# Selective state-space scan over context, gated, normalized, with SwiGLU feed-forward

A Trainium2 kernel in raw Bass, and a series of changes to it. Each change is traced through the code, then its result is given.

The kernel handles eight units, four batches of two 256-token halves, and each unit runs eight slots of two scan states. TensorE does the projections, transposes and feed-forward matmuls, ScalarE the activations and decays, VectorE the scans, convolutions and gating, and GpSimd the scaling by C, the pair sums and the reciprocal square roots. While unit `u` scans, the engines prepare unit `u + 1` and run the norm and feed-forward of earlier units; the preparation and the norm share the two `ps_misc` banks. Every engine issues its own queue in program order, and counted semaphores order the sharing between queues and, where it is needed, within a queue. The feed-forward's gate and up weights are split into a high part kept in SBUF and a low part stored to `low_parts` in DRAM and streamed back through `wlow`.

## The inputs

The reference program's inputs, by name, type and shape:

~~~text
x: float32 [4, 512, 512]
ctx_1024: float32 [4, 512, 256]
L0_xattn_in_proj_w: float32 [512, 256]
L0_xattn_conv_w: float32 [512, 4]
L0_xattn_conv_b: float32 [512]
L0_xattn_x_proj_w: float32 [48, 512]
L0_xattn_dt_proj_w: float32 [512, 16]
L0_xattn_dt_proj_b: float32 [512]
L0_xattn_A_log: float32 [512, 16]
L0_xattn_D: float32 [512]
L0_ffn_w_gate: float32 [2048, 512]
L0_ffn_w_up: float32 [2048, 512]
L0_ffn_w_down: float32 [512, 2048]
~~~

## The kernel

This version passes the check below.

~~~python
from contextlib import ExitStack
import numpy as np
import concourse.bass as bass
from concourse import mybir
P = 128
BATCH, SEQ, DIM = 4, 512, 512
CTX = 256
CHAN = 512
NST = 16
TAPS = 4
RANK = 16
HID = 2048
EPS = 1e-5
L = 256
HALVES = SEQ // L
UNITS = BATCH * HALVES
ET = CHAN // P
CT = CTX // P
DT = DIM // P
TT = L // P
HT = HID // P
SLOTS = 8
LAG = 2
XBUF = 4
GU = 2 * DT * P
EARLY = 8
F32 = mybir.dt.float32
F32R = mybir.dt.float32r
ALU = mybir.AluOpType
ACT = mybir.ActivationFunctionType
def wait(eng, sem, count):
    if not isinstance(count, int) or count > 0:
        eng.wait_ge(sem, count)
def build(nc, ctx_t, x, w_in, conv_w, conv_b, w_x, w_dt, dt_b, a_log, d_skip, w_gu, w_down, out):
    x_chan = x.rearrange("b (e p) t -> b p e t", p=P)
    x_tok = x.rearrange("b (h t p) d -> (b h) p t d", p=P, t=TT)
    out_tok = out.rearrange("b (h t p) d -> (b h) p t d", p=P, t=TT)
    low_parts = nc.dram_tensor("low_parts", (HT, P, GU), F32, kind="Internal").ap()
    bc_rows = nc.dram_tensor("bc_rows", (UNITS, 2, NST, L), F32, kind="Internal").ap()
    with ExitStack() as stack:
        def sb(name, shape, dtype=F32):
            return stack.enter_context(nc.sbuf_tensor(name, shape, dtype))
        def sem(name):
            return stack.enter_context(nc.semaphore(name))
        whigh = sb("whigh", [P, HT, GU], F32R)
        wlow = [sb(f"wlow{i}", [P, GU], F32R) for i in range(2)]
        wd = sb("wd", [P, HID // P, DIM])
        win = sb("win", [P, CT, CHAN])
        wx = sb("wx", [P, ET, RANK + 2 * NST])
        wdt = sb("wdt", [RANK, CHAN])
        cw = sb("cw", [P, ET, TAPS])
        cb = sb("cb", [P, ET])
        dtb = sb("dtb", [P, ET])
        decay = sb("decay", [P, ET, NST])
        dhalf = sb("dhalf", [P, ET])
        ident = sb("ident", [P, P])
        neghalf = sb("neghalf", [P, ET])
        epsilon = sb("epsilon", [P, ET])
        ctxs = sb("ctxs", [P, CT, L])
        xch = sb("xch", [P, ET, DIM])
        xin = sb("xin", [P, ET, TAPS - 1 + L])
        nohead = sb("nohead", [P, ET, TAPS - 1])
        u2 = sb("u2", [P, ET, L])
        tmp = sb("tmp", [P, ET, L])
        zs = sb("zs", [P, ET, L])
        xdbl = sb("xdbl", [RANK + 2 * NST, L])
        delta = [sb(f"delta{h}", [P, ET, L]) for h in range(2)]
        du = [sb(f"du{h}", [P, ET, L]) for h in range(2)]
        gate = [sb(f"gate{h}", [P, ET, L]) for h in range(2)]
        acc = [sb(f"acc{h}", [P, ET, L]) for h in range(2)]
        x2 = [sb(f"x2{h}", [P, TT, DIM]) for h in range(2)]
        st = [sb(f"st{i}", [P, ET, L]) for i in range(XBUF)]
        pair = sb("pair", [P, ET, L])
        carry = sb("carry", [P, ET, NST])
        first = sb("first", [P, ET, NST])
        passed = sb("passed", [P, ET, NST])
        bc = [sb(f"bc{i}", [P, 2, 2, L]) for i in range(2)]
        xhigh = sb("xhigh", [P, DT, L], F32R)
        xlow = sb("xlow", [P, DT, L], F32R)
        th = [sb(f"th{i}", [P, L]) for i in range(2)]
        gu = [sb(f"gu{i}", [P, L]) for i in range(2)]
        waiter = sb("waiter", [P, 1])
        zst = sb("zst", [P, ET, 6])
        zmv = sb("zmv", [P, ET, 2])
        zr = sb("zr", [P, ET])
        znb = sb("znb", [P, ET])
        yst = sb("yst", [P, TT, 6])
        ymv = sb("ymv", [P, TT, 2])
        yr = sb("yr", [P, TT])
        ynb = sb("ynb", [P, TT])
        ps_gu = [stack.enter_context(nc.psum_tensor(f"ps_gu{i}", [P, 2 * L], F32)) for i in range(2)]
        ps_da = [stack.enter_context(nc.psum_tensor(f"ps_da{i}", [P, 2, L], F32)) for i in range(2)]
        ps_down = [stack.enter_context(nc.psum_tensor(f"ps_down{i}", [P, DIM], F32)) for i in range(TT)]
        ps_misc = [stack.enter_context(nc.psum_tensor(f"ps_misc{i}", [P, 2 * L], F32)) for i in range(2)]
        small_loaded = sem("small_loaded")
        raw_loaded = [sem(f"raw_loaded{i}") for i in range(2)]
        high_made = sem("high_made")
        low_made = sem("low_made")
        low_stored = [sem(f"low_stored{i}") for i in range(2)]
        wlow_loaded = [sem(f"wlow_loaded{i}") for i in range(2)]
        wd_loaded = sem("wd_loaded")
        ctx_loaded = sem("ctx_loaded")
        xch_loaded = sem("xch_loaded")
        x2_loaded = [sem(f"x2_loaded{h}") for h in range(2)]
        rows_stored = sem("rows_stored")
        bc_loaded = [sem(f"bc_loaded{i}") for i in range(2)]
        out_stored = sem("out_stored")
        consts_made = sem("consts_made")
        decay_made = sem("decay_made")
        zeros_made = sem("zeros_made")
        proj_done = sem("proj_done")
        xdbl_done = sem("xdbl_done")
        dt_done = sem("dt_done")
        yt_done = sem("yt_done")
        xht_done = sem("xht_done")
        gateup_done = sem("gateup_done")
        down_done = sem("down_done")
        xin_ready = sem("xin_ready")
        head_ready = sem("head_ready")
        uth_ready = sem("uth_ready")
        xdbl_ready = sem("xdbl_ready")
        dt_read = sem("dt_read")
        soft_step = sem("soft_step")
        z_ready = sem("z_ready")
        zth_ready = sem("zth_ready")
        acc_started = sem("acc_started")
        decays_ready = sem("decays_ready")
        first_ready = sem("first_ready")
        xh_ready = sem("xh_ready")
        xht_ready = sem("xht_ready")
        tanh_ready = sem("tanh_ready")
        conv_started = sem("conv_started")
        conv_step = sem("conv_step")
        rstd_step = sem("rstd_step")
        yrstd_step = sem("yrstd_step")
        scaled = sem("scaled")
        paired = sem("paired")
        u_ready = sem("u_ready")
        delta_ready = sem("delta_ready")
        du_ready = sem("du_ready")
        stats_step = sem("stats_step")
        znb_ready = sem("znb_ready")
        zgate_ready = sem("zgate_ready")
        first_made = sem("first_made")
        passed_on = sem("passed_on")
        input_ready = sem("input_ready")
        seeded = sem("seeded")
        scanned = sem("scanned")
        saved = sem("saved")
        added = sem("added")
        yg_ready = sem("yg_ready")
        x2_ready = sem("x2_ready")
        ystats_step = sem("ystats_step")
        ynb_ready = sem("ynb_ready")
        xlow_ready = sem("xlow_ready")
        silu_ready = sem("silu_ready")
        gu_ready = sem("gu_ready")
        out_ready = sem("out_ready")
        block = stack.enter_context(nc.Block())
        def schedule(eng, unit):
            unit(0, 0, False)
            unit(0, 1, False)
            unit(1, 0, False)
            with eng.Fori(0, BATCH - 2) as i:
                unit(i + 1, 1, True)
                unit(i + 2, 0, True)
            unit(BATCH - 1, 1, False)
            unit(BATCH, 0, False)
            unit(BATCH, 1, False)
        def parts(u, inside, jp):
            scans = inside or u < UNITS
            prepares = inside or u < UNITS - 1
            w, q = (u - 1, jp - LAG) if jp >= LAG else (u - 2, SLOTS - LAG + jp)
            feeds = inside or 0 <= w < UNITS
            return scans, prepares, (w, q) if feeds else None
        @block.sync
        def _(sp):
            def load_ctx(u):
                wait(sp, proj_done, 2 * u)
                sp.dma_start(ctxs[:], ctx_t[bass.ds(u, 1)].rearrange("o p c t -> (o p) c t")).then_inc(ctx_loaded, 16)
            def load_xch(b):
                wait(sp, z_ready, HALVES * b)
                sp.dma_start(xch[:], x_chan[bass.ds(b, 1)].rearrange("o p e t -> (o p) e t")).then_inc(xch_loaded, 16)
            def load_x2(u, h):
                if isinstance(u, int) and u < 2:
                    sp.wait_ge(low_made, HT)
                wait(sp, out_stored, 16 * (u - 1))
                sp.dma_start(x2[h][:], x_tok[bass.ds(u, 1)].rearrange("o p t d -> (o p) t d")).then_inc(x2_loaded[h], 16)
            def load_bc(u, jp):
                if jp == 0:
                    sp.wait_ge(rows_stored, 16 * (u + 1))
                wait(sp, input_ready, NST * u + 2 * (jp - 1))
                wait(sp, scaled, NST * u + 2 * (jp - 1))
                src = bc_rows[bass.ds(u, 1), :, 2 * jp:2 * jp + 2, :].rearrange("o a n t -> o a (n t)")
                sp.dma_start(bc[jp % 2][:].rearrange("p a n t -> p a (n t)"),
                             src.broadcast_to([P, 2, 2 * L])).then_inc(bc_loaded[jp % 2], 16)
            def store_rows(u):
                sp.wait_ge(xdbl_ready, u + 1)
                sp.dma_start(bc_rows[bass.ds(u, 1)].rearrange("o a n t -> (o a n) t"),
                             xdbl[RANK:, :]).then_inc(rows_stored, 16)
            def store_out(w, h):
                sp.wait_ge(out_ready, 2 * (w + 1))
                sp.dma_start(out_tok[bass.ds(w, 1)].rearrange("o p t d -> (o p) t d"), x2[h][:]).then_inc(out_stored, 16)
            def load_raw(tile):
                wait(sp, low_made, tile - 1)
                sp.dma_start(x2[tile % 2][:].rearrange("p t d -> p (t d)"), w_gu[tile]).then_inc(raw_loaded[tile % 2], 16)
            def store_low(tile):
                sp.wait_ge(low_made, tile + 1)
                sp.dma_start(low_parts[tile], wlow[tile % 2][:].bitcast(F32)).then_inc(low_stored[tile % 2], 16)
            load_ctx(0)
            for dst, src in ((win, w_in), (cw, conv_w), (cb, conv_b), (dtb, dt_b), (decay, a_log), (dhalf, d_skip),
                             (wx, w_x), (wdt, w_dt)):
                sp.dma_start(dst[:], src).then_inc(small_loaded, 16)
            load_xch(0)
            for tile in range(EARLY):
                load_raw(tile)
                if tile >= 2:
                    store_low(tile - 2)
            store_rows(0)
            load_bc(0, 0)
            load_bc(0, 1)
            def unit(b, h, inside):
                u = HALVES * b + h
                for jp in range(SLOTS):
                    scans, prepares, ffn = parts(u, inside, jp)
                    if prepares and jp == 0:
                        load_ctx(u + 1)
                        if h == 1:
                            load_xch(b + 1)
                    if scans and jp < SLOTS - 2:
                        load_bc(u, jp + 2)
                    if not inside and u == 0:
                        share = (HT - EARLY) // SLOTS
                        for tile in range(EARLY + jp * share, EARLY + (jp + 1) * share):
                            load_raw(tile)
                            store_low(tile - 2)
                        some = slice(jp * HT // SLOTS, (jp + 1) * HT // SLOTS)
                        sp.dma_start(wd[:, some, :], w_down[:, some, :]).then_inc(wd_loaded, 16)
                        if jp == SLOTS - 1:
                            store_low(HT - 2)
                            store_low(HT - 1)
                            load_x2(0, 0)
                            load_x2(1, 1)
                            for i in range(2):
                                sp.wait_ge(low_stored[0], 16 * HT // 2)
                                sp.wait_ge(low_stored[1], 16 * HT // 2)
                                sp.dma_start(wlow[i][:].bitcast(F32), low_parts[i]).then_inc(wlow_loaded[i], 16)
                    if ffn and ffn[1] == 1:
                        if inside or u >= 2:
                            store_out(u - 2, h)
                        if scans and (inside or u >= 2):
                            load_x2(u, h)
                    if prepares and jp == 4:
                        store_rows(u + 1)
                    if prepares and jp >= SLOTS - 2:
                        load_bc(u + 1, jp - (SLOTS - 2))
            schedule(sp, unit)
            store_out(UNITS - 1, (UNITS - 1) % 2)
            for i in range(2):
                sp.wait_ge(low_stored[i], 16 * HT // 2)
            sp.wait_ge(rows_stored, 16 * UNITS)
            sp.wait_ge(out_stored, 16 * UNITS)
        @block.tensor
        def _(pe):
            def project_in(u):
                pe.wait_ge(ctx_loaded, 16 * (u + 1))
                wait(pe, dt_read, 2 * u)
                wait(pe, xlow_ready, 2 * (u - 1))
                for et in range(ET):
                    for c in range(CT):
                        mm = nc.tensor.matmul(ps_misc[et // 2][:, (et % 2) * L:(et % 2 + 1) * L],
                                              win[:, c, et * P:(et + 1) * P], ctxs[:, c, :],
                                              start=(c == 0), stop=(c == CT - 1))
                    if et % 2 == 1:
                        mm.then_inc(proj_done, 1)
            def project_x(u):
                pe.wait_ge(u_ready, u + 1)
                pe.wait_ge(xin_ready, 2 * u + 1)
                for et in range(ET):
                    mm = nc.tensor.matmul(ps_misc[0][0:RANK + 2 * NST, 0:L], wx[:, et, :], u2[:, et, :],
                                          start=(et == 0), stop=(et == ET - 1))
                mm.then_inc(xdbl_done, 1)
            def project_dt(u):
                pe.wait_ge(xin_ready, 2 * u + 2)
                pe.wait_ge(xdbl_ready, u + 1)
                for et in range(ET):
                    mm = nc.tensor.matmul(ps_misc[1 - et // 2][:, (et % 2) * L:(et % 2 + 1) * L],
                                          wdt[:, et * P:(et + 1) * P], xdbl[0:RANK, :], start=True, stop=True)
                    if et % 2 == 1:
                        mm.then_inc(dt_done, 1)
            def transpose_y(u, h, prepared):
                pe.wait_ge(yg_ready, u + 1)
                pe.wait_ge(dt_read, 2 * (u + 2) if prepared else 2 * (u + 1))
                wait(pe, xlow_ready, 2 * u)
                for t in range(TT):
                    for et in range(ET):
                        mm = nc.tensor.transpose(ps_misc[t][:, et * P:(et + 1) * P], gate[h][:, et, t * P:(t + 1) * P],
                                                 ident[:])
                    mm.then_inc(yt_done, 1)
            def transpose_norm(u, h):
                rows = gate[h][:].rearrange("p e t -> p (e t)").rearrange("p (t d) -> p t d", t=TT)
                for t in range(TT):
                    pe.wait_ge(xh_ready, 2 * u + t + 1)
                    for k in range(DT):
                        mm = nc.tensor.transpose(ps_misc[t][:, k * P:(k + 1) * P], rows[:, t, k * P:(k + 1) * P],
                                                 ident[:])
                    mm.then_inc(xht_done, 1)
            def down(w, tile):
                g = HT * w + tile
                pe.wait_ge(gu_ready, g + 1)
                if tile == 0:
                    wait(pe, out_ready, 2 * w)
                for t in range(TT):
                    mm = nc.tensor.matmul(ps_down[t][:], gu[tile % 2][:, t * P:(t + 1) * P], wd[:, tile, :],
                                          start=(tile == 0), stop=(tile == HT - 1))
                mm.then_inc(down_done, 1)
            def feed(w, tile, begins):
                g = HT * w + tile
                if tile == 0:
                    if not begins:
                        down(w - 1, HT - 1)
                    pe.wait_ge(xlow_ready, 2 * (w + 1))
                wait(pe, gu_ready, g - 1)
                pe.wait_ge(wlow_loaded[tile % 2], 16 * (HT // 2 * w + tile // 2 + 1))
                for i in range(2):
                    for k in range(DT):
                        cols = slice((i * DT + k) * P, (i * DT + k + 1) * P)
                        products = ((whigh[:, tile, cols], xhigh), (whigh[:, tile, cols], xlow),
                                    (wlow[tile % 2][:, cols], xhigh))
                        for m, (weights, rows) in enumerate(products):
                            mm = nc.tensor.matmul(ps_gu[tile % 2][:, i * L:(i + 1) * L], weights, rows[:, k, :],
                                                  start=(k == 0 and m == 0), stop=(k == DT - 1 and m == 2))
                mm.then_inc(gateup_done, 1)
                if tile > 0:
                    down(w, tile - 1)
            pe.wait_ge(small_loaded, 16 * 8)
            project_in(0)
            project_x(0)
            project_dt(0)
            pe.wait_ge(consts_made, 4)
            def unit(b, h, inside):
                u = HALVES * b + h
                for jp in range(SLOTS):
                    scans, prepares, ffn = parts(u, inside, jp)
                    if ffn:
                        w, q = ffn
                        begins = not inside and w == 0
                        if begins and q == 0:
                            pe.wait_ge(high_made, HT)
                            pe.wait_ge(wd_loaded, 16 * SLOTS)
                        feed(w, 2 * q, begins)
                        feed(w, 2 * q + 1, begins)
                    if jp == LAG - 1 and (inside or 0 < u <= UNITS):
                        transpose_norm(u - 1, 1 - h)
                    if prepares and jp == 2:
                        project_in(u + 1)
                    if prepares and jp == 4:
                        project_x(u + 1)
                    if prepares and jp == 5:
                        project_dt(u + 1)
                if scans:
                    transpose_y(u, h, prepares)
            schedule(pe, unit)
            down(UNITS - 1, HT - 1)
        @block.scalar
        def _(act):
            def take_in(u, h):
                wait(act, conv_step, (TAPS - 1) * u)
                nc.scalar.activation(xin[:, :, 0:TAPS - 1], xin[:, :, L:L + TAPS - 1] if h else nohead[:],
                                     ACT.Copy).then_inc(head_ready, 1)
                act.wait_ge(head_ready, u + 1)
                for i in range(2):
                    act.wait_ge(proj_done, 2 * u + i + 1)
                    nc.scalar.activation(xin[:, 2 * i:2 * i + 2, TAPS - 1:],
                                         ps_misc[i][:].rearrange("p (e t) -> p e t", e=2), ACT.Copy).then_inc(xin_ready, 1)
            def start_conv(u):
                act.wait_ge(xin_ready, 2 * (u + 1))
                wait(act, xdbl_done, u)
                wait(act, du_ready, u)
                wait(act, acc_started, u)
                for et in range(ET):
                    a = nc.scalar.activation(u2[:, et, :], xin[:, et, 0:L], ACT.Identity, scale=cw[:, et, 0:1],
                                             bias=cb[:, et:et + 1])
                a.then_inc(conv_started, 1)
            def tanh_u(u):
                act.wait_ge(conv_step, (TAPS - 1) * (u + 1))
                wait(act, delta_ready, u)
                nc.scalar.activation(tmp[:], u2[:], ACT.Tanh, scale=0.5).then_inc(uth_ready, 1)
            def norm_z(u, h, b):
                act.wait_ge(znb_ready, b + 1)
                wait(act, zgate_ready, u)
                for et in range(ET):
                    a = nc.scalar.activation(zs[:, et, :], xch[:, et, h * L:(h + 1) * L], ACT.Identity,
                                             scale=zr[:, et:et + 1], bias=znb[:, et:et + 1])
                a.then_inc(z_ready, 1)
            def tanh_z(u):
                act.wait_ge(z_ready, u + 1)
                act.wait_ge(u_ready, u + 1)
                nc.scalar.activation(tmp[:], zs[:], ACT.Tanh, scale=0.5).then_inc(zth_ready, 1)
            def take_rows(u):
                act.wait_ge(xdbl_done, u + 1)
                wait(act, rows_stored, 16 * u)
                wait(act, dt_done, 2 * u)
                nc.scalar.activation(xdbl[:], ps_misc[0][0:RANK + 2 * NST, 0:L], ACT.Copy, scale=0.5).then_inc(xdbl_ready, 1)
            def soften(u, h):
                act.wait_ge(zgate_ready, u + 1)
                for et in range(ET):
                    if et % 2 == 0:
                        act.wait_ge(dt_done, 2 * u + et // 2 + 1)
                    src = ps_misc[1 - et // 2][:, (et % 2) * L:(et % 2 + 1) * L]
                    nc.scalar.activation(delta[h][:, et, :], src, ACT.Relu, bias=dtb[:, et:et + 1])
                    a = nc.scalar.activation(tmp[:, et, :], src, ACT.Abs, bias=dtb[:, et:et + 1])
                    if et % 2 == 1:
                        a.then_inc(dt_read, 1)
                act.wait_ge(dt_read, 2 * (u + 1))
                nc.scalar.activation(tmp[:], tmp[:], ACT.Exp, scale=-1.0).then_inc(soft_step, 1)
                act.wait_ge(soft_step, 2 * u + 1)
                nc.scalar.activation(tmp[:], tmp[:], ACT.Ln, bias=1.0).then_inc(soft_step, 1)
            def start_acc(u, h):
                act.wait_ge(u_ready, u + 1)
                wait(act, yg_ready, u - 1)
                for et in range(ET):
                    a = nc.scalar.activation(acc[h][:, et, :], u2[:, et, :], ACT.Copy, scale=dhalf[:, et:et + 1])
                a.then_inc(acc_started, 1)
            def decays(u, h, n):
                if n == 0:
                    act.wait_ge(delta_ready, u + 1)
                for i in range(2):
                    wait(act, scanned, 2 * (NST * u + n - 1) + i + 1)
                    for e in range(2):
                        et = 2 * i + e
                        a = nc.scalar.activation(ps_da[i][:, e, 1:], delta[h][:, et, 1:], ACT.Exp,
                                                 scale=decay[:, et, n:n + 1])
                    a.then_inc(decays_ready, 1)
            def first_decays(b):
                act.wait_ge(first_made, b + 1)
                nc.scalar.activation(first[:], first[:], ACT.Exp).then_inc(first_ready, 1)
            def split_high(tile):
                act.wait_ge(raw_loaded[tile % 2], 16 * (tile // 2 + 1))
                nc.scalar.activation(whigh[:, tile, :], x2[tile % 2][:].rearrange("p t d -> p (t d)"), ACT.Copy
                                     ).then_inc(high_made, 1)
            def tanh_gate(w, tile, more):
                g = HT * w + tile
                act.wait_ge(gateup_done, g + 1)
                if more:
                    act.dma_start(wlow[tile % 2][:].bitcast(F32), low_parts[(tile + 2) % HT]).then_inc(wlow_loaded[tile % 2], 16)
                wait(act, gu_ready, g - 1)
                nc.scalar.activation(th[tile % 2][:], ps_gu[tile % 2][:, 0:L], ACT.Tanh, scale=0.5).then_inc(tanh_ready, 1)
            def norm_y(u, h):
                act.wait_ge(ynb_ready, u + 1)
                act.wait_ge(yt_done, 2 * (u + 1))
                rows = gate[h][:].rearrange("p e t -> p (e t)").rearrange("p (t d) -> p t d", t=TT)
                for t in range(TT):
                    nc.scalar.activation(rows[:, t, :], x2[h][:, t, :], ACT.Identity, scale=yr[:, t:t + 1],
                                         bias=ynb[:, t:t + 1]).then_inc(xh_ready, 1)
            def take_norm(u):
                wait(act, gateup_done, HT * u)
                for t in range(TT):
                    act.wait_ge(xht_done, 2 * u + t + 1)
                    nc.scalar.activation(xhigh[:, :, t * P:(t + 1) * P],
                                         ps_misc[t][:].rearrange("p (k l) -> p k l", k=DT), ACT.Copy).then_inc(xht_ready, 1)
            act.wait_ge(small_loaded, 16 * 8)
            nc.scalar.activation(decay[:], decay[:], ACT.Exp).then_inc(decay_made, 1)
            act.wait_ge(decay_made, 1)
            nc.scalar.activation(decay[:], decay[:], ACT.Copy, scale=-1.0).then_inc(decay_made, 1)
            nc.scalar.activation(dhalf[:], dhalf[:], ACT.Copy, scale=0.5).then_inc(decay_made, 1)
            act.wait_ge(zeros_made, 3)
            act.wait_ge(decay_made, 3)
            take_in(0, 0)
            start_conv(0)
            norm_z(0, 0, 0)
            split_high(0)
            split_high(1)
            tanh_u(0)
            split_high(2)
            tanh_z(0)
            split_high(3)
            take_rows(0)
            split_high(4)
            soften(0, 0)
            split_high(5)
            start_acc(0, 0)
            decays(0, 0, 0)
            split_high(6)
            split_high(7)
            def unit(b, h, inside):
                u = HALVES * b + h
                for jp in range(SLOTS):
                    scans, prepares, ffn = parts(u, inside, jp)
                    if ffn:
                        w, q = ffn
                        tanh_gate(w, 2 * q, inside or w < UNITS - 1 or q < SLOTS - 1)
                    if scans:
                        decays(u, h, 2 * jp + 1)
                    if not inside and u == 0:
                        share = (HT - EARLY) // SLOTS
                        for tile in range(EARLY + jp * share, EARLY + (jp + 1) * share):
                            split_high(tile)
                    if ffn:
                        tanh_gate(w, 2 * q + 1, inside or w < UNITS - 1 or q < SLOTS - 1)
                    if prepares and h == 0 and jp == SLOTS - 1:
                        first_decays(b)
                    if scans and jp < SLOTS - 1:
                        decays(u, h, 2 * jp + 2)
                    elif prepares and jp == SLOTS - 1:
                        decays(u + 1, 1 - h, 0)
                    if jp == 0 and (inside or 0 < u <= UNITS):
                        norm_y(u - 1, 1 - h)
                    if jp == LAG - 1 and (inside or 0 < u <= UNITS):
                        take_norm(u - 1)
                    if prepares:
                        if jp == 2:
                            take_in(u + 1, 1 - h)
                            start_conv(u + 1)
                        if jp == 3:
                            norm_z(u + 1, 1 - h, b + h)
                            tanh_u(u + 1)
                        if jp == 4:
                            tanh_z(u + 1)
                            take_rows(u + 1)
                        if jp == 5:
                            soften(u + 1, 1 - h)
                        if jp == 6:
                            start_acc(u + 1, 1 - h)
            schedule(act, unit)
        @block.gpsimd
        def _(pool):
            def rstd_z(b):
                pool.wait_ge(stats_step, 2 * (b + 1))
                wait(pool, z_ready, HALVES * b)
                nc.gpsimd.tensor_tensor(zr[:], zmv[:, :, 1], epsilon[:], ALU.add).then_inc(rstd_step, 1)
                pool.wait_ge(rstd_step, 2 * b + 1)
                nc.gpsimd.tensor_tensor(zr[:], zr[:], neghalf[:], ALU.pow).then_inc(rstd_step, 1)
            def rstd_y(u):
                pool.wait_ge(ystats_step, 2 * (u + 1))
                wait(pool, xh_ready, 2 * u)
                nc.gpsimd.tensor_tensor(yr[:], ymv[:, :, 1], epsilon[:, 0:TT], ALU.add).then_inc(yrstd_step, 1)
                pool.wait_ge(yrstd_step, 2 * u + 1)
                nc.gpsimd.tensor_tensor(yr[:], yr[:], neghalf[:, 0:TT], ALU.pow).then_inc(yrstd_step, 1)
            def split_low(tile):
                pool.wait_ge(raw_loaded[tile % 2], 16 * (tile // 2 + 1))
                pool.wait_ge(high_made, tile + 1)
                wait(pool, low_stored[tile % 2], 16 * (tile // 2))
                nc.gpsimd.tensor_tensor(wlow[tile % 2][:], x2[tile % 2][:].rearrange("p t d -> p (t d)"),
                                        whigh[:, tile, :].bitcast(F32), ALU.subtract).then_inc(low_made, 1)
            def scale(u, h, b, n):
                if n % 2 == 0:
                    pool.wait_ge(bc_loaded[n // 2 % 2], 16 * (SLOTS // 2 * u + n // 4 + 1))
                pool.wait_ge(scanned, 2 * (NST * u + n + 1))
                if h == 0:
                    pool.wait_ge(saved, NST * b + n + 1)
                s = st[n % XBUF]
                nc.gpsimd.tensor_tensor(s[:], s[:], bc[n // 2 % 2][:, 1, n % 2:n % 2 + 1, :].broadcast_to([P, ET, L]),
                                        ALU.mult).then_inc(scaled, 1)
            def add_pair(u, jp):
                pool.wait_ge(scaled, NST * u + 2 * jp + 2)
                wait(pool, added, SLOTS * u + jp)
                nc.gpsimd.tensor_tensor(pair[:], st[2 * jp % XBUF][:], st[(2 * jp + 1) % XBUF][:], ALU.add
                                        ).then_inc(paired, 1)
            pool.memset(neghalf[:], -0.5).then_inc(consts_made, 1)
            pool.memset(epsilon[:], EPS).then_inc(consts_made, 1)
            pool.memset(ident[:], 0.0).then_inc(consts_made, 1)
            pool.wait_ge(consts_made, 3)
            pool.affine_select(out=ident[:], in_=ident[:], compare_op=ALU.not_equal, fill=1.0, base=0,
                               pattern=[[-1, P]], channel_multiplier=1).then_inc(consts_made, 1)
            pool.wait_ge(small_loaded, 16 * 8)
            rstd_z(0)
            for tile in range(EARLY):
                split_low(tile)
            def unit(b, h, inside):
                u = HALVES * b + h
                for jp in range(SLOTS):
                    scans, prepares, ffn = parts(u, inside, jp)
                    if jp == 0 and (inside or 0 < u <= UNITS):
                        rstd_y(u - 1)
                    if scans:
                        scale(u, h, b, 2 * jp)
                        scale(u, h, b, 2 * jp + 1)
                        add_pair(u, jp)
                    if not inside and u == 0:
                        share = (HT - EARLY) // SLOTS
                        for tile in range(EARLY + jp * share, EARLY + (jp + 1) * share):
                            split_low(tile)
                    if prepares and jp == 2 and h == 1:
                        rstd_z(b + 1)
            schedule(pool, unit)
        @block.vector
        def _(dve):
            def stats_z(b):
                dve.wait_ge(xch_loaded, 16 * (b + 1))
                wait(dve, znb_ready, b)
                for et in range(ET):
                    i = nc.vector.bn_stats(zst[:, et, :], xch[:, et, :])
                i.then_inc(stats_step, 1)
                dve.wait_ge(stats_step, 2 * b + 1)
                nc.vector.memset(waiter[:], 0.0)
                for et in range(ET):
                    i = nc.vector.bn_aggr(zmv[:, et, :], zst[:, et, :])
                i.then_inc(stats_step, 1)
            def shift_z(b):
                dve.wait_ge(rstd_step, 2 * (b + 1))
                nc.vector.scalar_tensor_tensor(znb[:], zmv[:, :, 0], -1.0, zr[:], ALU.mult, ALU.mult).then_inc(znb_ready, 1)
            def convolve(u, taps):
                for tap in taps:
                    if tap == 1:
                        dve.wait_ge(conv_started, u + 1)
                    else:
                        dve.wait_ge(conv_step, (TAPS - 1) * u + tap - 1)
                    for et in range(ET):
                        i = nc.vector.scalar_tensor_tensor(u2[:, et, :], xin[:, et, tap:tap + L], cw[:, et, tap:tap + 1],
                                                           u2[:, et, :], ALU.mult, ALU.add)
                    i.then_inc(conv_step, 1)
            def silu_u(u):
                dve.wait_ge(uth_ready, u + 1)
                nc.vector.scalar_tensor_tensor(u2[:], tmp[:], 1.0, u2[:], ALU.add, ALU.mult).then_inc(u_ready, 1)
            def silu_z(u, h):
                dve.wait_ge(zth_ready, u + 1)
                wait(dve, xht_done, 2 * (u - 1))
                nc.vector.scalar_tensor_tensor(gate[h][:], tmp[:], 1.0, zs[:], ALU.add, ALU.mult).then_inc(zgate_ready, 1)
            def step_u(u, h):
                dve.wait_ge(soft_step, 2 * (u + 1))
                nc.vector.tensor_tensor(delta[h][:], delta[h][:], tmp[:], ALU.add).then_inc(delta_ready, 1)
                dve.wait_ge(delta_ready, u + 1)
                nc.vector.scalar_tensor_tensor(du[h][:], delta[h][:], 0.5, u2[:], ALU.mult, ALU.mult).then_inc(du_ready, 1)
            def make_first(b):
                for et in range(ET):
                    i = nc.vector.tensor_scalar(first[:, et, :], decay[:, et, :], delta[1][:, et, 0:1], None, ALU.mult)
                i.then_inc(first_made, 1)
            def pass_on(b):
                dve.wait_ge(first_ready, b + 1)
                dve.wait_ge(saved, NST * (b + 1))
                nc.vector.tensor_tensor(passed[:], carry[:], first[:], ALU.mult).then_inc(passed_on, 1)
            def feed_state(u, h, b, n):
                s = st[n % XBUF]
                if n == 0:
                    dve.wait_ge(du_ready, u + 1)
                if n % 2 == 0:
                    dve.wait_ge(bc_loaded[n // 2 % 2], 16 * (SLOTS // 2 * u + n // 4 + 1))
                    wait(dve, paired, SLOTS * u + n // 2 - 1)
                nc.vector.tensor_tensor(s[:], du[h][:], bc[n // 2 % 2][:, 0, n % 2:n % 2 + 1, :].broadcast_to([P, ET, L]),
                                        ALU.mult).then_inc(input_ready, 1)
            def seed(u, b, n):
                s = st[n % XBUF]
                dve.wait_ge(input_ready, NST * u + n + 1)
                dve.wait_ge(passed_on, b + 1)
                nc.vector.tensor_tensor(s[:, :, 0], s[:, :, 0], passed[:, :, n], ALU.add).then_inc(seeded, 1)
            def scan(u, h, b, n):
                dve.wait_ge(input_ready, NST * u + n + 1)
                if h == 1:
                    dve.wait_ge(seeded, NST * b + n + 1)
                for i in range(2):
                    flat = st[n % XBUF][:, 2 * i:2 * i + 2, :].rearrange("p e t -> p (e t)")
                    dve.wait_ge(decays_ready, 2 * (NST * u + n) + i + 1)
                    nc.vector.tensor_tensor_scan(flat, ps_da[i][:].rearrange("p e t -> p (e t)"), flat, 0.0,
                                                 ALU.mult, ALU.add).then_inc(scanned, 1)
            def save(u, b, n):
                dve.wait_ge(scanned, 2 * (NST * u + n + 1))
                nc.vector.tensor_copy(carry[:, :, n], st[n % XBUF][:, :, L - 1]).then_inc(saved, 1)
            def add(u, h, jp):
                if jp == 0:
                    dve.wait_ge(acc_started, u + 1)
                dve.wait_ge(paired, SLOTS * u + jp + 1)
                wait(dve, added, SLOTS * u + jp)
                nc.vector.tensor_tensor(acc[h][:], acc[h][:], pair[:], ALU.add).then_inc(added, 1)
            def gate_y(u, h):
                dve.wait_ge(added, SLOTS * (u + 1))
                dve.wait_ge(zgate_ready, u + 1)
                nc.vector.scalar_tensor_tensor(gate[h][:], acc[h][:], 0.5, gate[h][:], ALU.mult, ALU.mult).then_inc(yg_ready, 1)
            def add_y(u, h, b):
                dve.wait_ge(x2_loaded[h], 16 * (b + 1))
                for t in range(TT):
                    dve.wait_ge(yt_done, 2 * u + t + 1)
                    nc.vector.tensor_tensor(x2[h][:, t, :], ps_misc[t][:], x2[h][:, t, :], ALU.add).then_inc(x2_ready, 1)
                for t in range(TT):
                    dve.wait_ge(x2_ready, 2 * u + t + 1)
                    i = nc.vector.bn_stats(yst[:, t, :], x2[h][:, t, :])
                i.then_inc(ystats_step, 1)
                dve.wait_ge(ystats_step, 2 * u + 1)
                wait(dve, ynb_ready, u)
                nc.vector.memset(waiter[:], 0.0)
                for t in range(TT):
                    i = nc.vector.bn_aggr(ymv[:, t, :], yst[:, t, :])
                i.then_inc(ystats_step, 1)
            def shift_y(u):
                dve.wait_ge(yrstd_step, 2 * (u + 1))
                nc.vector.scalar_tensor_tensor(ynb[:], ymv[:, :, 0], -1.0, yr[:], ALU.mult, ALU.mult).then_inc(ynb_ready, 1)
            def take_low(u):
                for t in range(TT):
                    dve.wait_ge(xht_ready, 2 * u + t + 1)
                    nc.vector.tensor_tensor(xlow[:, :, t * P:(t + 1) * P],
                                            ps_misc[t][:].rearrange("p (k l) -> p k l", k=DT),
                                            xhigh[:, :, t * P:(t + 1) * P].bitcast(F32), ALU.subtract
                                            ).then_inc(xlow_ready, 1)
            def silu_gate(w, tile):
                g = HT * w + tile
                dve.wait_ge(tanh_ready, g + 1)
                nc.vector.scalar_tensor_tensor(th[tile % 2][:], th[tile % 2][:], 1.0, ps_gu[tile % 2][:, 0:L],
                                               ALU.add, ALU.mult).then_inc(silu_ready, 1)
            def times_up(w, tile):
                g = HT * w + tile
                dve.wait_ge(silu_ready, g + 1)
                wait(dve, down_done, g - 1)
                nc.vector.tensor_tensor(gu[tile % 2][:], th[tile % 2][:], ps_gu[tile % 2][:, L:2 * L], ALU.mult
                                        ).then_inc(gu_ready, 1)
            def finish(w, h):
                dve.wait_ge(down_done, HT * (w + 1))
                for t in range(TT):
                    nc.vector.scalar_tensor_tensor(x2[h][:, t, :], ps_down[t][:], 0.5, x2[h][:, t, :], ALU.mult, ALU.add
                                                   ).then_inc(out_ready, 1)
            nc.vector.memset(nohead[:], 0.0).then_inc(zeros_made, 1)
            for bank in ps_da:
                nc.vector.memset(bank[:, :, 0], 0.0).then_inc(zeros_made, 1)
            stats_z(0)
            shift_z(0)
            dve.wait_ge(small_loaded, 16 * 8)
            convolve(0, range(1, TAPS))
            silu_u(0)
            silu_z(0, 0)
            step_u(0, 0)
            def unit(b, h, inside):
                u = HALVES * b + h
                for jp in range(SLOTS):
                    scans, prepares, ffn = parts(u, inside, jp)
                    if jp == 0 and h == 1 and scans:
                        pass_on(b)
                    for n in (2 * jp, 2 * jp + 1):
                        if scans:
                            feed_state(u, h, b, n)
                        if ffn:
                            w, tile = ffn[0], 2 * ffn[1] + n % 2
                            silu_gate(w, tile)
                        if scans and h == 1:
                            seed(u, b, n)
                        if ffn:
                            times_up(w, tile)
                        if n == 4 and (inside or u >= 2) and ffn:
                            finish(u - 2, h)
                        if n == 0 and (inside or 0 < u <= UNITS):
                            add_y(u - 1, 1 - h, b if h else b - 1)
                        if scans:
                            scan(u, h, b, n)
                        if n == 1 and (inside or 0 < u <= UNITS):
                            shift_y(u - 1)
                        if n == 2 * LAG - 1 and (inside or 0 < u <= UNITS):
                            take_low(u - 1)
                        if prepares and n == 6:
                            convolve(u + 1, [1])
                        if prepares and n == 7:
                            convolve(u + 1, [2, 3])
                        if prepares and n == 8:
                            silu_u(u + 1)
                        if scans and h == 0:
                            save(u, b, n)
                    if scans and jp > 0:
                        add(u, h, jp - 1)
                    if prepares:
                        if jp == 1 and h == 1:
                            stats_z(b + 1)
                        if jp == 2 and h == 1:
                            shift_z(b + 1)
                        if jp == 4:
                            silu_z(u + 1, 1 - h)
                        if jp == 6:
                            step_u(u + 1, 1 - h)
                            if h == 0:
                                make_first(b)
                if scans:
                    add(u, h, SLOTS - 1)
                    gate_y(u, h)
            schedule(dve, unit)
            finish(UNITS - 1, (UNITS - 1) % 2)
def program(nc, shapes):
    ins = [nc.dram_tensor(f"in_{name}", shape, F32, kind="ExternalInput").ap() for name, shape in shapes]
    out = nc.dram_tensor("out_0", (BATCH, SEQ, DIM), F32, kind="ExternalOutput").ap()
    build(nc, *ins, out)
def kernel(x, ctx_1024, L0_xattn_in_proj_w, L0_xattn_conv_w, L0_xattn_conv_b, L0_xattn_x_proj_w, L0_xattn_dt_proj_w,
           L0_xattn_dt_proj_b, L0_xattn_A_log, L0_xattn_D, L0_ffn_w_gate, L0_ffn_w_up, L0_ffn_w_down):
    import concourse.bacc as bacc
    from concourse.bass_utils import run_bass_kernel_spmd
    def tiled(a):
        a = np.asarray(a)
        return a.reshape(-1, P, *a.shape[1:]).swapaxes(0, 1)
    ctx = np.asarray(ctx_1024).reshape(UNITS, L, CT, P).transpose(0, 3, 2, 1)
    gate_up = np.stack([np.asarray(L0_ffn_w_gate), np.asarray(L0_ffn_w_up)]).reshape(2, HT, P, DT, P)
    arrays = {
        "ctx": ctx,
        "x": np.asarray(x),
        "w_in": tiled(np.asarray(L0_xattn_in_proj_w).T),
        "conv_w": tiled(L0_xattn_conv_w),
        "conv_b": tiled(L0_xattn_conv_b),
        "w_x": tiled(np.asarray(L0_xattn_x_proj_w).T),
        "w_dt": np.asarray(L0_xattn_dt_proj_w).T,
        "dt_b": tiled(L0_xattn_dt_proj_b),
        "a_log": tiled(L0_xattn_A_log),
        "d_skip": tiled(L0_xattn_D),
        "w_gu": gate_up.transpose(1, 4, 0, 3, 2).reshape(HT, P, GU),
        "w_down": tiled(np.asarray(L0_ffn_w_down).T),
    }
    arrays = {name: np.ascontiguousarray(a) for name, a in arrays.items()}
    nc = bacc.Bacc("TRN2", target_bir_lowering=False, num_devices=1, dynamic_dma_scratch_size=2048)
    program(nc, [(name, a.shape) for name, a in arrays.items()])
    r = run_bass_kernel_spmd(nc, [{f"in_{name}": a for name, a in arrays.items()}], core_ids=[0])
    return np.asarray(r.results[0]["out_0"])
~~~

## The check

Each version is built for the chip and then run in the instruction-level simulator with its race detector on. The run must end, and the outputs must be finite and agree with the reference within bounds. A version can fail by a data race (a PSUM bank conflict among them), a semaphore race, a deadlock, NaN or inf, wrong values, a read of memory that it has not written, or a refusal by the build. The simulator fills memory that was never written with NaN and refuses most reads of bytes that still belong to an earlier tile.

## Change 1, to the kernel above

~~~diff
--- before.py
+++ after.py
@@ -288,9 +288,9 @@
                                           wdt[:, et * P:(et + 1) * P], xdbl[0:RANK, :], start=True, stop=True)
                     if et % 2 == 1:
                         mm.then_inc(dt_done, 1)
-            def transpose_y(u, h, prepared):
+            def transpose_y(u, h):
                 pe.wait_ge(yg_ready, u + 1)
-                pe.wait_ge(dt_read, 2 * (u + 2) if prepared else 2 * (u + 1))
+                pe.wait_ge(dt_read, min(2 * (u + 2), 2 * UNITS) if isinstance(u, int) else 2 * (u + 2))
                 wait(pe, xlow_ready, 2 * u)
                 for t in range(TT):
                     for et in range(ET):
@@ -349,6 +349,9 @@
                             pe.wait_ge(high_made, HT)
                             pe.wait_ge(wd_loaded, 16 * SLOTS)
                         feed(w, 2 * q, begins)
+                    if jp == 0 and (inside or 0 < u <= UNITS):
+                        transpose_y(u - 1, 1 - h)
+                    if ffn:
                         feed(w, 2 * q + 1, begins)
                     if jp == LAG - 1 and (inside or 0 < u <= UNITS):
                         transpose_norm(u - 1, 1 - h)
@@ -358,8 +361,6 @@
                         project_x(u + 1)
                     if prepares and jp == 5:
                         project_dt(u + 1)
-                if scans:
-                    transpose_y(u, h, prepares)
             schedule(pe, unit)
             down(UNITS - 1, HT - 1)
         @block.scalar
@@ -504,7 +505,7 @@
                         decays(u, h, 2 * jp + 2)
                     elif prepares and jp == SLOTS - 1:
                         decays(u + 1, 1 - h, 0)
-                    if jp == 0 and (inside or 0 < u <= UNITS):
+                    if jp == 1 and (inside or 0 < u <= UNITS):
                         norm_y(u - 1, 1 - h)
                     if jp == LAG - 1 and (inside or 0 < u <= UNITS):
                         take_norm(u - 1)
@@ -571,10 +572,11 @@
                 u = HALVES * b + h
                 for jp in range(SLOTS):
                     scans, prepares, ffn = parts(u, inside, jp)
-                    if jp == 0 and (inside or 0 < u <= UNITS):
+                    if scans:
+                        scale(u, h, b, 2 * jp)
+                    if jp == 1 and (inside or 0 < u <= UNITS):
                         rstd_y(u - 1)
                     if scans:
-                        scale(u, h, b, 2 * jp)
                         scale(u, h, b, 2 * jp + 1)
                         add_pair(u, jp)
                     if not inside and u == 0:
@@ -735,22 +737,28 @@
                             times_up(w, tile)
                         if n == 4 and (inside or u >= 2) and ffn:
                             finish(u - 2, h)
-                        if n == 0 and (inside or 0 < u <= UNITS):
-                            add_y(u - 1, 1 - h, b if h else b - 1)
                         if scans:
                             scan(u, h, b, n)
-                        if n == 1 and (inside or 0 < u <= UNITS):
-                            shift_y(u - 1)
+                            if h == 0:
+                                save(u, b, n)
+                        if inside or 0 < u <= UNITS:
+                            if n == 0:
+                                add(u - 1, 1 - h, SLOTS - 1)
+                                gate_y(u - 1, 1 - h)
+                            if n == 1:
+                                add_y(u - 1, 1 - h, b if h else b - 1)
+                            if n == 2:
+                                shift_y(u - 1)
                         if n == 2 * LAG - 1 and (inside or 0 < u <= UNITS):
                             take_low(u - 1)
+                        if prepares and n == 6 and h == 1:
+                            shift_z(b + 1)
                         if prepares and n == 6:
                             convolve(u + 1, [1])
                         if prepares and n == 7:
                             convolve(u + 1, [2, 3])
                         if prepares and n == 8:
                             silu_u(u + 1)
-                        if scans and h == 0:
-                            save(u, b, n)
                     if scans and jp > 0:
                         add(u, h, jp - 1)
                     if prepares:
@@ -764,9 +772,6 @@
                             step_u(u + 1, 1 - h)
                             if h == 0:
                                 make_first(b)
-                if scans:
-                    add(u, h, SLOTS - 1)
-                    gate_y(u, h)
             schedule(dve, unit)
             finish(UNITS - 1, (UNITS - 1) % 2)
 def program(nc, shapes):
~~~

The change moves a unit's last `add`, `gate_y` and `transpose_y` into the next unit, shifts the norm steps later, moves `save` up behind `scan`, and adds a `shift_z` call at `n == 6`. Two things are to be checked: whether `transpose_y` writes `ps_misc` only after its earlier contents are read, and whether `znb_ready` holds the count `norm_z` and `stats_z` assume for each batch.

In unit `u`, `transpose_y(u - 1, 1 - h)` follows `project_dt(u)`, issued at `jp == 5` of unit `u - 1`. `soften(u)` reads both `ps_misc` banks and posts `dt_read` twice, so the wait for 2(u + 1) passes only after those reads; for `u` = 8 `min` caps it at 16, all that eight units post. The `xlow_ready` wait, here 2(u - 1), covers `take_low(u - 2)`, the last reader of the earlier transposes. Of the tensor queue's work in that slot, `gate_y(u - 1, 1 - h)` needs only `feed(w, 2 * q)`, ahead of the transpose. Nothing unread is overwritten, and no circle forms.

`shift_z(b + 1)` runs twice when `h == 1`, so `znb_ready` goes 1, 3, 5, 7, ahead of the batch. Yet `norm_z` stands behind `decays(u, h, 8)`, which awaits the scan of state 7, queued behind both shifts; the Trainium skill's page "PSUM — Partial Sum Buffer" calls that queue strict FIFO. Both shifts follow `rstd_z`, whose `z_ready` wait covers the old batch's readers. `scan`'s `input_ready` wait separates the shifts. `stats_z` rewrites `zmv` only after awaiting its own later `bn_stats`.

Verdict: it passes the check.

Result: the version passed the check.

## Change 2, on top of change 1

~~~diff
--- before.py
+++ after.py
@@ -759,13 +759,13 @@
                             convolve(u + 1, [2, 3])
                         if prepares and n == 8:
                             silu_u(u + 1)
+                        if scans and h == 0:
+                            save(u, b, n)
                     if scans and jp > 0:
                         add(u, h, jp - 1)
                     if prepares:
                         if jp == 1 and h == 1:
                             stats_z(b + 1)
-                        if jp == 2 and h == 1:
-                            shift_z(b + 1)
                         if jp == 4:
                             silu_z(u + 1, 1 - h)
                         if jp == 6:
~~~

The change removes the `shift_z` call at `jp == 2` and adds a `save` call after the convolution steps of each state when `h == 0`. Two things are to be checked: whether the remaining `shift_z` call posts `znb_ready` in time for `norm_z`, and whether every `save` reads `st` before `scale` overwrites it, under the count that `saved` then holds.

`stats_z(b + 1)` stands at `jp == 1`, `rstd_z(b + 1)` on GpSimd at `jp == 2`, and the remaining `shift_z(b + 1)` at `n == 6`. It posts `znb_ready` once per batch, giving b + 2, the count `norm_z` awaits for batch b + 1. This place holds.

For `h == 0`, `save(u, b, n)` now stands twice in one pass over `n`. In unit 0 at state 0 no condition between the two is true: `0 < u` fails and `n` is not 6, 7 or 8. The copies are adjacent on the vector queue, and both write `carry[:, :, 0]`. Both await `scanned` at 2, posted by the scans before the first copy, and nothing between them awaits `saved`. The Trainium skill's page "VectorE: DVE Perf Modes" says the drain is no visibility fence, so the second write of `carry` is unordered against the first.

Alone, that pair stores equal values and would not harm a chip. The second fault would: `scale` for state 0 is released by the first copy's `saved` and can overwrite `st[0]` under the second copy's read. The `carry` pair is met first, since it needs only two adjacent issues, while `scale` needs the first copy completed.

Verdict: it fails with a data race.

Result: the version failed with a data race.

~~~text
RaceCondition: Single-core race (core 0)
WRITE(carry) without proper synchronization with prior op WRITE(carry) which is DVE instruction #33, but this WRITE is only synchronized with DVE instructions through #32.
Prior Instruction I-6438 : DVE TensorCopy wait:S[scanned]>=2 out=[dt.float32@carry_set:[[64, 128], [16, 4]]] in=[dt.float32@st0_set+255:[[1024, 128], [256, 4]]]  update:S[saved]++1
Current Instruction I-6440 : DVE TensorCopy wait:S[scanned]>=2 out=[dt.float32@carry_set:[[64, 128], [16, 4]]] in=[dt.float32@st0_set+255:[[1024, 128], [256, 4]]]  update:S[saved]++1
~~~

## Change 3, on top of change 1

~~~diff
--- before.py
+++ after.py
@@ -764,14 +764,15 @@
                     if prepares:
                         if jp == 1 and h == 1:
                             stats_z(b + 1)
-                        if jp == 2 and h == 1:
-                            shift_z(b + 1)
                         if jp == 4:
                             silu_z(u + 1, 1 - h)
                         if jp == 6:
                             step_u(u + 1, 1 - h)
                             if h == 0:
                                 make_first(b)
+                if scans:
+                    add(u, h, SLOTS - 1)
+                    gate_y(u, h)
             schedule(dve, unit)
             finish(UNITS - 1, (UNITS - 1) % 2)
 def program(nc, shapes):
~~~

The change removes the `shift_z` call at `jp == 2` and places `add(u, h, SLOTS - 1)` and `gate_y(u, h)` at the end of each scanning unit. Two things are to be checked: whether each unit's last `pair` enters `acc` once and `gate` is multiplied once, with `added` and `yg_ready` counting accordingly, and whether `norm_z` reads `znb` only after its batch's `shift_z`.

`add(u - 1, 1 - h, SLOTS - 1)` and `gate_y(u - 1, 1 - h)` still stand at `n == 0` of the next unit, so both now run twice for each unit. In unit 0 the slots post `added` seven times and the call at the unit's end makes eight. The first `gate_y(0, 0)` awaits 8 and so follows that add.

In unit 1 the repeated add of slot 7 awaits `added` at 7, rewrites `acc[0]` and will post 9. The repeated `gate_y` right behind it again awaits 8, true since unit 0, and `zgate_ready` at 1, also old. The newest vector work this queue has awaited is `seed`, through `seeded` in `scan`; two scans and the repeated add come after it. `gate_y` therefore reads `acc[0]` while its latest write is unordered, a data race. That same `gate_y` would also rewrite `gate[0]` under `transpose_y`, released by the first `yg_ready`, but an instruction reads `acc` before it writes `gate`.

The other place holds: the `shift_z` at `n == 6` posts `znb_ready` to b + 2, the count `norm_z` awaits.

Verdict: it fails with a data race.

Result: the version failed with a data race.

~~~text
RaceCondition: Single-core race (core 0)
READ(acc0) without proper synchronization with prior op WRITE(acc0) which is DVE instruction #128, but this READ is only synchronized with DVE instructions through #125.
Prior Instruction I-6644 : DVE TensorTensor wait:S[added]>=7 out=[dt.float32@acc0_set:[[1024, 128], [1, 1024]]] in=[dt.float32@acc0_set:[[1024, 128], [1, 1024]], dt.float32@pair_set:[[1024, 128], [1, 1024]]] op=AluOpType.add  update:S[added]++1
[cut]
~~~

## Change 4, on top of change 1

~~~diff
--- before.py
+++ after.py
@@ -764,8 +764,6 @@
                     if prepares:
                         if jp == 1 and h == 1:
                             stats_z(b + 1)
-                        if jp == 2 and h == 1:
-                            shift_z(b + 1)
                         if jp == 4:
                             silu_z(u + 1, 1 - h)
                         if jp == 6:
~~~

The change removes the `shift_z(b + 1)` call at `jp == 2`, so that the call at `n == 6` is the one left in the vector engine's unit. Two things are to be checked: whether `rstd_z` can complete without work that the vector engine queues behind `shift_z`, and whether `znb_ready` reaches `b + 1` only when `znb` holds the values of the batch that `norm_z` reads.

`rstd_z(b + 1)` sits on GpSimd behind `add_pair(u, 2)`. That pair needs the scans of states 4 and 5 and `added` at 8u + 2, which `add(u, h, jp - 1)` posts at the end of slot 2. `rstd_z` itself awaits `stats_step` at 2(b + 2), from `stats_z(b + 1)` at the end of slot 1, and `z_ready` at 2(b + 1), whose last post is the `norm_z` issued in unit `u - 1`. The vector engine queues `shift_z(b + 1)` at `n == 6`, in slot 3, behind all of this. `rstd_z` needs nothing that follows `shift_z`.

`shift_z(0)` brings `znb_ready` to 1, and units 1, 3 and 5 add one each. The count is b + 2 exactly when `shift_z(b + 1)` has written `znb`, and `norm_z(u + 1, 1 - h, b + h)` awaits b + 2 when `h` is 1. The rewrite itself follows `rstd_step`, hence `z_ready` at 2(b + 1), so both halves of batch b have read `znb`. `stats_z(b + 1)` awaits b + 1, posted by `shift_z(b)`, before it rewrites `zmv`.

Verdict: it passes the check.

Result: the version passed the check.

## Change 5, on top of change 4

~~~diff
--- before.py
+++ after.py
@@ -572,11 +572,10 @@
                 u = HALVES * b + h
                 for jp in range(SLOTS):
                     scans, prepares, ffn = parts(u, inside, jp)
+                    if jp == 0 and (inside or 0 < u <= UNITS):
+                        rstd_y(u - 1)
                     if scans:
                         scale(u, h, b, 2 * jp)
-                    if jp == 1 and (inside or 0 < u <= UNITS):
-                        rstd_y(u - 1)
-                    if scans:
                         scale(u, h, b, 2 * jp + 1)
                         add_pair(u, jp)
                     if not inside and u == 0:
~~~

The change moves `rstd_y(u - 1)` on the GpSimd queue from between the two `scale` calls of `jp == 1` to ahead of the first `scale` of `jp == 0`. Two things are to be checked: whether the vector engine can reach the `ystats_step` increments of `add_y` without a `scale` or `add_pair` queued behind `rstd_y`, and whether `yr` is rewritten only after `shift_y` and `norm_y` have read it.

In unit `u`, `add_y(u - 1, ...)` stands at `n == 1`. Ahead of it, `feed_state` for state 0 awaits `paired` at 8u - 1, state 1 awaits none, and `add(u - 1, 1 - h, SLOTS - 1)` awaits 8u; all those pairs belong to unit `u - 1`, ahead of `rstd_y` on GpSimd. The first `bc` loads await `scaled` at 16u - 2 and 16u, again unit `u - 1`. `scan` for state 1 needs `decays`, which awaits only the scan of state 0. `yt_done` comes from `transpose_y(u - 1, 1 - h)`, which needs `yg_ready` from `n == 0`. So `ystats_step` reaches 2u with no `scale` or `add_pair` of unit `u`, and GpSimd passes `rstd_y`.

`yr` is read by `shift_y` and `norm_y`. `rstd_y(u - 1)` awaits `xh_ready` at 2(u - 1), two posts for each of units 0 to u - 2, so `norm_y(u - 2, ...)` has read it. That `norm_y` awaited `ynb_ready` at u - 1, posted by `shift_y(u - 2)`, so the other reader is done too. The move leaves both waits in `rstd_y`, ahead of its first write to `yr`.

Verdict: it passes the check.

Result: the version passed the check.
